# A change to a kernel

A Trainium2 kernel in raw Bass. Each change is traced through the code before it is run; then its result is given, and at the end why.

## The inputs

The reference program's inputs, by name, type and shape:

~~~text
x: float32 [8, 64, 64, 96]
L0_conv_in_proj_w: float32 [384, 96]
L0_conv_conv_w: float32 [192, 1, 3, 3]
L0_conv_conv_b: float32 [192]
L0_conv_x_proj_w: float32 [4, 38, 192]
L0_conv_dt_proj_w: float32 [4, 192, 6]
L0_conv_dt_proj_b: float32 [4, 192]
L0_conv_A_logs: float32 [768, 16]
L0_conv_Ds: float32 [768]
L0_conv_ln_g: float32 [192]
L0_conv_ln_b: float32 [192]
L0_conv_out_proj_w: float32 [96, 192]
L1_conv_W1: float32 [384, 96]
L1_conv_b1: float32 [384]
L1_conv_W2: float32 [96, 384]
L1_conv_b2: float32 [96]
L1_conv_coef: float32 [384, 3]
~~~

## The kernel

This version passes the check below. Parts that the changes do not touch are left out, as marked.

~~~python
from contextlib import ExitStack
import numpy as np
import concourse.bass as bass
from concourse import mybir
ALU = mybir.AluOpType
ACT = mybir.ActivationFunctionType
AX = mybir.AxisListType
F32 = mybir.dt.float32
F32R = mybir.dt.float32r
NB = 8
HW = 64
L = HW * HW
C = 96
ND = 192
NS = 16
NK = 4
NR = 6
HID = 384
PADW = HW + 2
TC = 1024
NCH = L // TC
NG = 4
NJ = 3
class Queue:
    def __init__(self, sem):
        self.sem = sem
        self.n = 0
        self.items = []
        self.waited = {}
    def wait(self, *marks):
        for m in marks:
            if m is None:
                continue
            sem, count = m
            if self.waited.get(sem.num, 0) < count:
                self.waited[sem.num] = count
                self.items.append((0, sem, count))
    def op(self, fn, *marks):
        self.wait(*marks)
        self.n += 1
        self.items.append((1, fn, self.sem, 1))
        return (self.sem, self.n)
    def emit(self, eng):
        for it in self.items:
            if it[0] == 0:
                eng.wait_ge(it[1], it[2])
            elif it[0] == 2:
                eng.preload_act_table_set("natural_log_exp_and_others")
            else:
                it[1](eng).then_inc(it[2], it[3])
class DmaRing:
    def __init__(self, queue, sems):
        self.queue = queue
        self.sems = sems
        self.counts = [0] * len(sems)
        self.i = 0
    def dma(self, out, in_, *marks):
        k = self.i % len(self.sems)
        self.i += 1
        if self.counts[k]:
            self.queue.wait((self.sems[k], self.counts[k]))
        self.queue.wait(*marks)
        self.counts[k] += 16
        self.queue.items.append((1, lambda e: e.dma_start(out, in_), self.sems[k], 16))
        return (self.sems[k], self.counts[k])
    def drain(self):
        for s, c in zip(self.sems, self.counts):
            if c:
                self.queue.wait((s, c))
class Phase:
    def __init__(self, nc, ctx, name):
        def sem(x):
            return ctx.enter_context(nc.semaphore(f"{name}_{x}"))
        self.nc = nc
        self.pe, self.ve, self.ac, self.po, self.sp = (Queue(sem(x)) for x in ("pe", "ve", "ac", "po", "sp"))
        self.ld = DmaRing(self.sp, [sem(f"ld{i}") for i in range(6)])
        self.st = DmaRing(self.sp, [sem(f"st{i}") for i in range(6)])
    def run(self):
        self.ld.drain()
        self.st.drain()
        with self.nc.Block() as block:
            @block.sync
            def _(e):
                self.sp.emit(e)
            @block.tensor
            def _(e):
                self.pe.emit(e)
            @block.vector
            def _(e):
                self.ve.emit(e)
            @block.scalar
            def _(e):
                self.ac.emit(e)
            @block.gpsimd
            def _(e):
                self.po.emit(e)
def pre_phase(nc, P, T, S):
    win, cwr, cb, gmat, eps = (T(n, s) for n, s in (
        ("win", [C, 2 * ND]), ("cwr", [C, 9, ND]), ("cb", [C, 2]), ("gmat", [C, C]), ("eps", [C, 1])))
    wtap = T("wtap", [C, 9, ND])
    m_w = [P.ld.dma(win[:], S["winT"]), P.ld.dma(cwr[:], S["cwr"]), P.ld.dma(cb[:], S["cb"]),
           P.ld.dma(gmat[:], S["gmat"])]
    m_eps = P.ve.op(lambda e: e.memset(eps[:], 1e-5))
    m_tap = None
    for t in range(9):
        m_tap = P.ve.op(lambda e, t=t: e.tensor_tensor(wtap[:, t, :], win[:, 0:ND], cwr[:, t, :], ALU.mult), *m_w)
    xt = [T(f"xt{i}", [C, L]) for i in range(2)]
    xp = [T(f"xp{i}", [C, PADW, PADW]) for i in range(2)]
    xs = [T(f"xs{i}", [C, 2048]) for i in range(4)]
    st = T("st", [C, 8, 6])
    mv = T("mv", [C, 8])
    ps = S["psum"]
    m_pad = [P.po.op(lambda e, i=i: e.memset(xp[i][:], 0.0)) for i in range(2)]
    xt_free = [None, None]
    xp_free = [None, None]
    ps_free = [None] * 8
    xs_free = [None] * 4
    mv_free = None
    pi = xi = 0
    for b in range(NB):
        s = b % 2
        m_x = P.ld.dma(xt[s][:], S["xT"][b], xt_free[s])
        for i in range(8):
            m = P.ve.op(lambda e, i=i, s=s: e.bn_stats(st[:, i, :], xt[s][:, i * 512:(i + 1) * 512]), m_x)
        m = P.ve.op(lambda e: e.bn_aggr(mv[:, 0:2], st[:].rearrange("p a b -> p (a b)")), m, mv_free)
        m = P.ve.op(lambda e: e.scalar_tensor_tensor(mv[:, 1:2], mv[:, 0:1], mv[:, 0:1], mv[:, 1:2], ALU.mult, ALU.add), m)
        g = pi % 8
        pi += 1
        m = P.pe.op(lambda e, g=g: e.matmul(ps[g][0:C, 0:2], gmat[:], mv[:, 0:2], start=True, stop=True),
                    m, m_w[3], ps_free[g])
        m = ps_free[g] = P.ve.op(lambda e, g=g: e.tensor_copy(mv[:, 2:4], ps[g][0:C, 0:2]), m)
        m = P.ve.op(lambda e: e.scalar_tensor_tensor(mv[:, 4:5], mv[:, 2:3], mv[:, 2:3], mv[:, 3:4], ALU.mult, ALU.subtract), m)
        m = P.ac.op(lambda e: e.activation(mv[:, 5:6], mv[:, 4:5], ACT.Ln, bias=eps[:], scale=-1.0), m, m_eps)
        m = P.ac.op(lambda e: e.activation(mv[:, 6:7], mv[:, 5:6], ACT.Exp, scale=-0.5), m)
        m = P.ve.op(lambda e: e.scalar_tensor_tensor(mv[:, 7:8], mv[:, 2:3], -1.0, mv[:, 6:7], ALU.mult, ALU.mult), m)
        m_n = P.ac.op(lambda e, s=s: e.activation(
            xp[s][:, 1:HW + 1, 1:HW + 1], xt[s][:].rearrange("p (h w) -> p h w", w=HW),
            ACT.Identity, bias=mv[:, 7:8], scale=mv[:, 6:7]), m, m_pad[s], xp_free[s])
        xt_free[s] = m_n
        mv_free = m_n
        for q in range(2):
            for kind in range(2):
                for half in range(2):
                    x = xi % 4
                    xi += 1
                    for r in range(4):
                        h0 = (q * 4 + r) * 8
                        g = pi % 8
                        pi += 1
                        def mm(e, g=g, s=s, h0=h0, half=half, kind=kind):
                            if kind == 1:
                                return e.matmul(ps[g][0:C, :], win[:, ND + half * C:ND + (half + 1) * C],
                                                xp[s][:, h0 + 1:h0 + 9, 1:HW + 1], start=True, stop=True)
                            for t in range(9):
                                i = e.matmul(ps[g][0:C, :], wtap[:, t, half * C:(half + 1) * C],
                                             xp[s][:, h0 + t // 3:h0 + t // 3 + 8, t % 3:t % 3 + HW],
                                             start=(t == 0), stop=(t == 8))
                            return i
                        m = P.pe.op(mm, m_n, m_tap, ps_free[g])
                        if r == 0:
                            P.ac.wait(xs_free[x])
                        bias = cb[:, half:half + 1] if kind == 0 else 0.0
                        m = ps_free[g] = P.ac.op(lambda e, g=g, x=x, r=r, bias=bias: e.activation(
                            xs[x][:, r * 512:(r + 1) * 512], ps[g][0:C, :], ACT.Silu, bias=bias), m, *m_w)
                        last_pe = (P.pe.sem, P.pe.n)
                    dst = S["xa"] if kind == 0 else S["sz"]
                    xs_free[x] = P.st.dma(dst[b, half, :, q * 2048:(q + 1) * 2048], xs[x][:], m)
        xp_free[s] = last_pe
    P.run()
def scan_phase(nc, P, T, S):
    wx = T("wx", [C, NK, 2, C])
    dtw = T("dtw", [38, NK * ND])
    dtb = T("dtb", [C, NK * 2])
    ndtb = T("ndtb", [C, NK * 2])
    ds = T("ds", [C, 2, NK])
    dsum = T("dsum", [C, 2])
    c20 = T("c20", [C, 1])
    am = T("am", [128, NK * 2 * NJ * NG])
    selbf = T("selbf", [C, 8, 128])
    selb = T("selb", [C, 8, 128], F32R)
    seld = T("seld", [C, NJ, 128])
    sely = T("sely", [128, 32])
    m_c = [P.ld.dma(wx[:], S["wx"]), P.ld.dma(dtw[32:38, :], S["dtw"]), P.ld.dma(dtb[:], S["dtb"]),
           P.ld.dma(ds[:], S["ds"]), P.ld.dma(am[:], S["alog"]), P.ld.dma(selbf[:], S["selb"]),
           P.ld.dma(seld[:], S["seld"]), P.ld.dma(sely[:], S["sely"])]
    P.ac.items.append((2,))
    m = P.ac.op(lambda e: e.activation(am[:], am[:], ACT.Exp), *m_c)
    m_am = P.ac.op(lambda e: e.mul(am[:], am[:], -1.0), m)
    m_sel = P.ve.op(lambda e: e.tensor_copy(selb[:], selbf[:]), *m_c)
    m_c20 = P.ve.op(lambda e: e.memset(c20[:], 20.0))
    m_nb = P.ve.op(lambda e: e.tensor_scalar(ndtb[:], dtb[:], -1.0, 20.0, ALU.mult, ALU.add))
    m_ds = P.ve.op(lambda e: e.tensor_reduce(dsum[:], ds[:], AX.X, ALU.add))
    u = T("u", [C, 2, L])
    ya = T("ya", [C, 2, L])
    rep = T("rep", [128, NG, 2, TC])
    NRING = 4
    dlr = T("dlr", [128, NRING, TC])
    dur = T("dur", [128, NRING, TC])
    NE, NH, NC_ = 3, 3, 4
    E = T("E", [128, NE, TC])
    H = T("H", [128, NH, TC])
    HC = T("HC", [128, NC_, TC])
    dl = T("dl", [C, TC])
    dlu = T("dlu", [C, TC])
    sx = T("sx", [C, TC], F32R)
    dts = T("dts", [38, TC])
    car = T("car", [128, 2 * NJ * NG])
    psum = S["psumall"]
    stage = [psum[:, 0:1024], psum[:, 1024:2048]]
    dbu = psum[:, 2048:3072]
    yps = psum[:, 3072:4096]
    free = {}
    stage_n = [0]
    def view(t, k, half, t0):
        if k % 2 == 0:
            return t[:, half, t0:t0 + TC]
        return t[:, half, :].rearrange("p (h w) -> p w h", w=HW)[:, t0 // HW:(t0 + TC) // HW, :]
    def viewn(t, k, half, t0, n):
        if k % 2 == 0:
            return t[:, half, t0:t0 + n]
        return t[:, half, :].rearrange("p (h w) -> p w h", w=HW)[:, t0 // HW:(t0 + n) // HW, :]
    def shaped(ap, k):
        return ap if k % 2 == 0 else ap.rearrange("p (w h) -> p w h", h=HW)
    def next_stage():
        i = stage_n[0] % 2
        stage_n[0] += 1
        return i, free.get(("stage", i))
    steps = [(b, k, ci, half) for b in range(NB) for k in range(NK) for ci in range(NCH) for half in range(2)]
    m_u = {}
    m_yinit = {}
    ring_n = [0]
    rep_ready = {}
    rep_used = {}
    slots = {}
    last_u_read = [None]
    u_reads = []
    def t_of(k, ci):
        return TC * (ci if k < 2 else NCH - 1 - ci)
    def load_u(b):
        m_u[b] = [P.ld.dma(u[:, h, :], S["xa"][b, h], *u_reads) for h in range(2)]
    def prep(n):
        b, k, ci, half = steps[n]
        t0 = t_of(k, ci)
        st = {}
        def xproj():
            i, fr = next_stage()
            def mm(e):
                for sub in range(2):
                    for h in range(2):
                        r = e.matmul(stage[i][0:C, sub * 512:(sub + 1) * 512], wx[:, k, h, :],
                                     viewn(u, k, h, t0 + sub * 512, 512), start=(h == 0), stop=(h == 1))
                return r
            m = P.pe.op(mm, fr, *m_u[b], *m_c)
            u_reads.append(m)
            md = P.ac.op(lambda e: e.copy(dts[32:38, :], stage[i][32:38, :]), m, free.get("dts"))
            ms = P.ac.op(lambda e: e.copy(sx[:], stage[i][0:C, :]), m, free.get("sx"))
            mv = P.ve.op(lambda e: e.tensor_tensor(sx[64:96, :], stage[i][64:96, :], sx[64:96, :], ALU.subtract), ms, md)
            free[("stage", i)] = mv
            st_sx[0] = mv
            st_dts[0] = md
        def reps(g):
            def f():
                for c in range(2):
                    i, fr = next_stage()
                    def mm(e, i=i, c=c):
                        for sub in range(2):
                            r = e.matmul(stage[i][:, sub * 512:(sub + 1) * 512], selb[:, 2 * g + c, :],
                                         sx[:, sub * 512:(sub + 1) * 512], start=True, stop=True)
                        return r
                    m = P.pe.op(mm, fr, st_sx[0], m_sel)
                    free["sx"] = m
                    mr = P.ac.op(lambda e, i=i, c=c: e.copy(rep[:, g, c, :], stage[i][:]), m,
                                 rep_used.get((g, c)))
                    free[("stage", i)] = mr
                    rep_ready[(g, c)] = mr
            return f
        def dt():
            i, fr = next_stage()
            def mm(e):
                for sub in range(2):
                    r = e.matmul(stage[i][0:C, sub * 512:(sub + 1) * 512],
                                 dtw[32:38, k * ND + half * C:k * ND + (half + 1) * C],
                                 dts[32:38, sub * 512:(sub + 1) * 512], start=True, stop=True)
                return r
            m = P.pe.op(mm, fr, st_dts[0], *m_c)
            free["dts"] = m
            kk = k * 2 + half
            m1 = P.ac.op(lambda e: e.activation(dlu[:], stage[i][0:C, :], ACT.Relu, bias=ndtb[:, kk:kk + 1], scale=-1.0),
                         m, free.get("dlu"), m_nb)
            m1 = P.ac.op(lambda e: e.activation(dlu[:], dlu[:], ACT.Exp, bias=c20[:], scale=-1.0), m1, m_c20)
            m1 = P.ac.op(lambda e: e.activation(dlu[:], dlu[:], ACT.Ln, bias=1.0), m1)
            st["ln"] = m1
            st["i"] = i
        def dlm():
            i = st["i"]
            kk = k * 2 + half
            m = P.ve.op(lambda e: e.scalar_tensor_tensor(dl[:], stage[i][0:C, :], dtb[:, kk:kk + 1], dlu[:], ALU.add, ALU.max),
                        st["ln"], free.get("dl"))
            free[("stage", i)] = m
            st["dl"] = m
        def dlum():
            m = P.po.op(lambda e: e.tensor_tensor(shaped(dlu[:], k), shaped(dl[:], k), view(u, k, half, t0), ALU.mult),
                        st["dl"], *m_u[b])
            u_reads.append(m)
            st["dlu"] = m
        def bc(j):
            def f():
                r = ring_n[0] % NRING
                ring_n[0] += 1
                slots[(n, j)] = r
                for (src, dst, key, mk) in ((dl, dlr, "dl", st["dl"]), (dlu, dur, "dlu", st["dlu"])):
                    i, fr = next_stage()
                    def mm(e, i=i, src=src):
                        for sub in range(2):
                            x = e.matmul(stage[i][:, sub * 512:(sub + 1) * 512], seld[:, j, :],
                                         src[:, sub * 512:(sub + 1) * 512], start=True, stop=True)
                        return x
                    m = P.pe.op(mm, fr, mk)
                    free[key] = m
                    ma = P.ac.op(lambda e, i=i, dst=dst: e.copy(dst[:, r, :], stage[i][:]), m,
                                 free.get((key, "ring", r)))
                    free[("stage", i)] = ma
                    slots[(n, j, key)] = ma
            return f
        parts = [[] for _ in range(12)]
        if half == 0:
            parts[0].append(xproj)
        parts[1].append(dt)
        parts[3].append(dlm)
        parts[4].append(dlum)
        parts[7].append(bc(0))
        parts[9].append(bc(1))
        parts[10].append(bc(2))
        if half == 0:
            parts[3].append(reps(0))
            parts[6].append(reps(1))
            parts[8].append(reps(2))
            parts[11].append(reps(3))
        return parts
    st_sx = [None]
    st_dts = [None]
    def unit(n, g, j, un):
        b, k, ci, half = steps[n]
        r = slots[(n, j)]
        ae = ((k * 2 + half) * NJ + j) * NG + g
        cc = (half * NJ + j) * NG + g
        e_, h_, c_ = un % NE, un % NH, un % NC_
        m_e = P.ac.op(lambda e: e.activation(E[:, e_, :], dlr[:, r, :], ACT.Exp, scale=am[:, ae:ae + 1]),
                      slots[(n, j, "dl")], free.get(("E", e_)), m_am)
        if g == NG - 1:
            free[("dl", "ring", r)] = m_e
        m = P.ve.op(lambda e: e.tensor_tensor(dbu, dur[:, r, :], rep[:, g, 0, :], ALU.mult),
                    slots[(n, j, "dlu")], rep_ready[(g, 0)], free.get("dbu"))
        if g == NG - 1:
            free[("dlu", "ring", r)] = m
        rep_used[(g, 0)] = m
        init = 0.0 if ci == 0 else car[:, cc:cc + 1]
        if k < 2:
            def scan(e):
                return e.tensor_tensor_scan(H[:, h_, :], E[:, e_, :], dbu, init, ALU.mult, ALU.add)
            last = TC - 1
        else:
            def scan(e):
                return e.tensor_tensor_scan(H[:, h_, ::-1], E[:, e_, ::-1], dbu[:, ::-1], init, ALU.mult, ALU.add)
            last = 0
        m_h = P.ve.op(scan, m, m_e, free.get(("H", h_)), free.get(("Hcar", h_)), free.get(("car", cc)))
        free["dbu"] = m_h
        free[("E", e_)] = m_h
        free[("HH", h_)] = m_h
        m_p = P.po.op(lambda e: e.tensor_tensor(HC[:, c_, :], H[:, h_, :], rep[:, g, 1, :], ALU.mult),
                      m_h, rep_ready[(g, 1)], free.get(("HC", c_)))
        rep_used[(g, 1)] = m_p
        free[("H", h_)] = m_p
        if ci < NCH - 1:
            carries.append((h_, cc, last, m_h))
        group.append((c_, j, m_p))
        if j == NJ - 1:
            items = list(group)
            group.clear()
            def mm(e, items=items):
                for sub in range(2):
                    for (c, jj, _) in items:
                        x = e.matmul(yps[32 * jj:32 * jj + 32, sub * 512:(sub + 1) * 512], sely[:],
                                     HC[:, c, sub * 512:(sub + 1) * 512], start=(g == 0), stop=(g == NG - 1))
                return x
            m = P.pe.op(mm, m_p, free.get("yps") if g == 0 else None)
            for (c, _, _) in items:
                free[("HC", c)] = m
            free["ydone"] = m
    group = []
    carries = []
    def carry():
        while carries:
            h_, cc, last, m_h = carries.pop(0)
            m = P.ac.op(lambda e, h_=h_, cc=cc, last=last: e.copy(car[:, cc:cc + 1], H[:, h_, last:last + 1]), m_h)
            free[("car", cc)] = m
            free[("Hcar", h_)] = m
    def yadd(n, done):
        b, k, ci, half = steps[n]
        t0 = t_of(k, ci)
        m = P.ve.op(lambda e: e.tensor_tensor(view(ya, k, half, t0), view(ya, k, half, t0), shaped(yps[0:C, :], k), ALU.add),
                    done, *m_yinit[b])
        free["yps"] = m
        return m
    load_u(0)
    for part in prep(0):
        for f in part:
            f()
    un = 0
    m_out = []
    pend = None
    for n, (b, k, ci, half) in enumerate(steps):
        nxt = prep(n + 1) if n + 1 < len(steps) and steps[n + 1][0] == b else None
        first = (k, ci, half) == (0, 0, 0)
        for x in range(12):
            g, j = divmod(x, NJ)
            unit(n, g, j, un)
            un += 1
            if x == 1 and pend is not None:
                pend()
                pend = None
            if first and x == 2:
                m_yinit[b] = [P.ac.op(lambda e, h=h: e.activation(ya[:, h, :], u[:, h, :], ACT.Copy, scale=dsum[:, h:h + 1]),
                                      *m_u[b], *m_out, m_ds) for h in range(2)]
                u_reads.extend(m_yinit[b])
            if nxt:
                for f in nxt[x]:
                    f()
            if len(carries) > 1 or (carries and x == 11):
                keep = [] if x == 11 else [carries.pop()]
                carry()
                carries.extend(keep)
        last_of_b = (k, ci, half) == (NK - 1, NCH - 1, 1)
        if last_of_b:
            m = yadd(n, free["ydone"])
            m_out = [P.st.dma(S["ya"][b, h], ya[:, h, :], m) for h in range(2)]
            if b + 1 < NB:
                load_u(b + 1)
                u_reads.clear()
                for part in prep(n + 1):
                    for f in part:
                        f()
        else:
            pend = lambda n=n, done=free["ydone"]: yadd(n, done)
    P.run()
def post_phase(nc, P, T, S):
    jm = T("jm", [C, C])
    lng = T("lng", [C, 2])
    lnb = T("lnb", [C, 2])
    eps = T("eps2", [C, 1])
    wo = T("wo", [C, 2, C])
    w1t = T("w1t", [C, HID])
    w1n = T("w1n", [128, 3, C])
# ... lines 454 to 463 left out
    mt = T("mt", [C, C])
    m_c = [P.ld.dma(a[:], S[n]) for a, n in ((jm, "jmat"), (lng, "lng"), (lnb, "lnb"), (wo, "woT"), (w1t, "w1T"),
                                             (w1n, "w1n"), (b1, "b1"), (w2t, "w2T"), (co, "coef"), (b2, "b2"),
                                             (ut, "upT"), (dn, "dnT"), (g2, "gmat2"))]
    m_k = [P.ve.op(lambda e: e.memset(eps[:], 1e-5)), P.ve.op(lambda e: e.memset(one[:], 1.0))]
    for m3 in range(3):
        m_k.append(P.ve.op(lambda e, m3=m3: e.tensor_scalar(w2s[:, m3, :], w2t[:, m3, :], co[:, m3, 2:3], None, ALU.mult), *m_c))
        m_k.append(P.ve.op(lambda e, m3=m3: e.tensor_scalar(w2c[:, m3, :], w2t[:, m3, :], co[:, m3, 1:2], None, ALU.mult)))
    ps = S["psum"]
    ps_free = [None] * 8
    pi = [0]
    def bank():
        g = pi[0] % 8
        pi[0] += 1
        return g, ps_free[g]
    g, fr = bank()
    def mm(e, g=g):
        for m3 in range(3):
            x = e.matmul(ps[g][0:C, 0:C], w1n[:, m3, :], w2c[:, m3, :], start=(m3 == 0), stop=(m3 == 2))
        return x
    m = P.pe.op(mm, *m_k, *m_c)
    m_mt = ps_free[g] = P.ve.op(lambda e, g=g: e.tensor_copy(mt[:], ps[g][0:C, 0:C]), m)
    y = T("y", [C, 2, L])
# ... lines 487 to 501 left out
    free = {}
    flip = [0]
    def evac(fn_a, fn_v, *marks):
        flip[0] += 1
        if flip[0] % 2:
            return P.ac.op(fn_a, *marks)
        return P.ve.op(fn_v, *marks)
    def copy2(dst, src, *marks):
        return evac(lambda e: e.copy(dst, src), lambda e: e.tensor_copy(dst, src), *marks)
    for b in range(NB):
        m_y = [P.ld.dma(y[:, h, :], S["ya"][b, h], free.get("y")) for h in range(2)]
        m_x1 = P.ld.dma(x1[:].rearrange("p w c -> p (w c)"), S["xh"][b], free.get("x1"))
        m_yd = None
        for q in range(8):
            s = q % 2
            sl = slice(q * 512, (q + 1) * 512)
            m_z = [P.ld.dma(sz[:, s, h, :], S["sz"][b, h, :, sl], free.get(("sz", s))) for h in range(2)]
            g, fr = bank()
            def mm(e, g=g, sl=sl):
                for h in range(2):
                    x = e.matmul(ps[g][0:C, :], jm[:], y[:, h, sl], start=(h == 0), stop=(h == 1))
                return x
            m = P.pe.op(mm, fr, *m_y, *m_c)
            for h in range(2):
                m = P.ve.op(lambda e, g=g, h=h, sl=sl: e.tensor_tensor(y[:, h, sl], y[:, h, sl], ps[g][0:C, :], ALU.subtract), m)
            ps_free[g] = m
            m = P.ac.op(lambda e, s=s, sl=sl: e.activation(sq[:, s, :, :], y[:, :, sl], ACT.Square), m, free.get(("sq", s)))
            g, fr = bank()
            def mm2(e, g=g, s=s):
                for h in range(2):
                    x = e.matmul(ps[g][0:C, :], jm[:], sq[:, s, h, :], start=(h == 0), stop=(h == 1))
                return x
            m = free[("sq", s)] = P.pe.op(mm2, fr, m)
            m = P.ac.op(lambda e, g=g, s=s: e.activation(rs[:, s, :], ps[g][0:C, :], ACT.Ln, bias=eps[:]), m, *m_k,
                        free.get(("rs", s)))
            ps_free[g] = m
            m = P.ac.op(lambda e, s=s: e.activation(rs[:, s, :], rs[:, s, :], ACT.Exp, scale=-0.5), m)
            for h in range(2):
                mh = P.ve.op(lambda e, h=h, s=s, sl=sl: e.tensor_tensor(y[:, h, sl], y[:, h, sl], rs[:, s, :], ALU.mult), m)
            free[("rs", s)] = mh
            for h in range(2):
                m = P.ac.op(lambda e, h=h, sl=sl: e.activation(y[:, h, sl], y[:, h, sl], ACT.Identity,
                                                               bias=lnb[:, h:h + 1], scale=lng[:, h:h + 1]), mh)
            for h in range(2):
                m_yd = P.po.op(lambda e, h=h, s=s, sl=sl: e.tensor_tensor(y[:, h, sl], y[:, h, sl], sz[:, s, h, :], ALU.mult),
                               m, *m_z)
            free[("sz", s)] = m_yd
        yv = y[:].rearrange("p a (h w) -> p a w h", w=HW)
        for w0 in range(0, HW, 4):
            g, fr = bank()
            def mm(e, g=g, w0=w0):
                for w in range(4):
                    for h in range(2):
                        x = e.matmul(ps[g][0:64, w * C:(w + 1) * C], yv[:, h, w0 + w, :], wo[:, h, :],
                                     start=(h == 0), stop=(h == 1))
                return x
            m = P.pe.op(mm, fr, m_yd)
            free["y"] = m
            m = ps_free[g] = P.ve.op(lambda e, g=g, w0=w0: e.tensor_tensor(
                x1[:, w0:w0 + 4, :], x1[:, w0:w0 + 4, :],
                ps[g][0:64, 0:4 * C].rearrange("p (w c) -> p w c", c=C), ALU.add), m, m_x1)
        m_x = m
        xsq = t1[0:64, 0:HW * C].rearrange("p (w c) -> p w c", c=C)
        ma = P.ac.op(lambda e: e.activation(xsq, x1[:], ACT.Square), m_x, free.get("t1"))
        m1 = P.ve.op(lambda e: e.tensor_reduce(s12[:, 0, :], x1[:].rearrange("p w c -> p c w"), AX.X, ALU.add), m_x,
                     free.get("s12"))
        m2 = P.ve.op(lambda e: e.tensor_reduce(s12[:, 1, :], xsq.rearrange("p w c -> p c w"), AX.X, ALU.add), ma)
        m_t1 = m2
        g, fr = bank()
        def mm(e, g=g):
            for i in range(2):
                x = e.matmul(ps[g][0:C, i:i + 1], s12[:, i, :], one[:, 0:1], start=True, stop=True)
            return x
        m = free["s12"] = P.pe.op(mm, fr, m1, m2)
        m = ps_free[g] = P.ve.op(lambda e, g=g: e.tensor_copy(cm[:, 0:2], ps[g][0:C, 0:2]), m, free.get("cm"))
        g, fr = bank()
        m = P.pe.op(lambda e, g=g: e.matmul(ps[g][0:C, 0:2], g2[:], cm[:, 0:2], start=True, stop=True), fr, m)
# ... lines 579 to 585 left out
        g, fr = bank()
        def mm(e, g=g):
            for i in range(3):
                x = e.matmul(ps[g][:, i:i + 1], w1t[:, i * 128:(i + 1) * 128], cm[:, 7:8], start=True, stop=True)
            return x
# ... lines 591 to 594 left out
        g, fr = bank()
        def mm(e, g=g):
            for i in range(3):
                x = e.matmul(ps[g][0:1, 0:C], vv[:, i:i + 1], w2t[:, i, :], start=(i == 0), stop=(i == 2))
            return x
# ... lines 600 to 603 left out
            def mm(e, g=g, c0=c0):
                for i in range(4):
                    x = e.matmul(ps[g][0:64, i * 128:(i + 1) * 128], x1[:, :, c0 + i], ut[:], start=True, stop=True)
                return x
# ... lines 608 to 616 left out
            def mm(e, g=g, h0=h0):
                for i in range(4):
                    x = e.matmul(ps[g][0:C, i * 128:(i + 1) * 128], t1v[:, :, h0 + i], ut[:], start=True, stop=True)
                return x
# ... lines 621 to 634 left out
            def mm(e, g=g, q=q, hh=hh):
                for i in range(4):
                    for m3 in range(3):
                        e.matmul(ps[g][:, i * C:(i + 1) * C], hs[:, hh, m3, i * 128:(i + 1) * 128], w2s[:, m3, :],
                                 start=(m3 == 0), stop=False)
                    x = e.matmul(ps[g][:, i * C:(i + 1) * C], xu[:, q % 3, i * 128:(i + 1) * 128], mts[:],
                                 start=False, stop=True)
                return x
# ... lines 643 to 649 left out
            def mm(e, g=g, c0=c0):
                for i in range(8):
                    x = e.matmul(ps[g][:, i * 64:(i + 1) * 64], t2[:, :, c0 + i], dn[:], start=True, stop=True)
                return x
# ... lines 654 to 658 left out
            def mm(e, g=g, c0=c0):
                e.matmul(ps[g][0:64, :], dn[:], t3[:, c0 * 64:(c0 + 8) * 64], start=True, stop=False)
                return e.matmul(ps[g][0:64, :], one[0:1, :], cr[0:1, c0:c0 + 8].unsqueeze(2).to_broadcast([1, 8, 64]),
                                start=False, stop=True)
# ... lines 663 to 669 left out
CONSTS = ["gmat", "gmat2", "jmat", "selb", "seld", "sely", "upT", "dnT"]
def build_program(nc, S):
    with ExitStack() as top:
        psum = top.enter_context(nc.psum_tensor("psum", [128, 4096], F32))
        S["psumall"] = psum
        S["psum"] = [psum[:, i * 512:(i + 1) * 512] for i in range(8)]
        for name, shape in (("xa", [NB, 2, C, L]), ("sz", [NB, 2, C, L]), ("ya", [NB, 2, C, L])):
            S[name] = nc.dram_tensor(f"scr_{name}", shape, F32, kind="Internal").ap()
        for name, phase in (("pre", pre_phase), ("scan", scan_phase), ("post", post_phase)):
            with ExitStack() as ctx:
                def T(n, shape, dt=F32):
                    return ctx.enter_context(nc.sbuf_tensor(n, shape, dt))
                phase(nc, Phase(nc, ctx, name), T, S)
# ... lines 683 to 687 left out
    selb = np.zeros((C, 8, 128), f)
# ... lines 689 to 693 left out
    seld = np.zeros((C, 3, 128), f)
# ... lines 695 to 698 left out
    def mask(edge):
        r = np.ones(128)
        r[33:96] = 0
        r[32] = r[96] = edge
        return r
    def operator(edge):
        return np.real(np.fft.ifft(np.fft.fft(np.eye(128), axis=0) * mask(edge)[:, None], axis=0))
# ... lines 706 to 741 left out
def kernel(**inputs):
# ... lines 743 to 747 left out
    arrays, S = {}, {}
    for name, a in data.items():
        arrays[f"in_{name}"] = a
        S[name] = nc.dram_tensor(f"in_{name}", a.shape, mybir.dt.from_np(a.dtype), kind="ExternalInput").ap()
    S["out"] = nc.dram_tensor("out_0_dram", (NB, HW, HW * C), F32, kind="ExternalOutput").ap()
# ... lines 753 to 756 left out
~~~

## The check

Each version is built for the chip and then run in the instruction-level simulator with its race detector on. The run must end, and the outputs must be finite and agree with the reference within bounds. A version can fail by a data race, a semaphore race, a deadlock, NaN or inf, wrong values, a read of memory that it has not written, or a refusal by the build. The simulator fills memory that was never written with NaN and refuses most reads of bytes that still belong to an earlier tile. The race detector takes semaphore waits and drains, with what follows from them, as order. Queue order serves between TensorE's matmuls and transposes, except in the row-tile case below; on another engine it does not order a compute instruction's write after an earlier compute instruction's read, whatever the distance. It also counts as data races, when nothing orders them, two engines on one PSUM bank and 32-partition quadrant, reads included; two matmuls from different row tiles of one tiling mode into one bank and quadrant; and two Pool instructions in which different Q7 cores both read or both write the same 16 partitions, the cores being counted from each operand's start partition. A wait on an engine's compute instruction covers its earlier compute instructions. Most reads of SBUF or PSUM bytes last written under another tensor's name are refused, padding included.

## Change 1, to the kernel above

~~~diff
--- before.py
+++ after.py
@@ -21,6 +21,16 @@
 NCH = L // TC
 NG = 4
 NJ = 3
+YLAG = 3
+FILL = ["x_pe", "x_ac", "x_ve", "dt_pe", "dt_ac", "dt_ve", "dt_po", "rep0_pe", "rep0_ac", "bc0_pe", "bc0_ac",
+        "bc1_pe", "bc1_ac", "bc2_pe", "bc2_ac", "rep1_pe", "rep1_ac"]
+PLAN_NEW_CHUNK = [(0, "x_pe"), (1, "x_ac"), (2, "x_ve dt_pe"), (3, "dt_ac"), (4, "dt_ve dt_po"), (6, "rep0_pe"),
+                  (7, "rep0_ac bc0_pe"), (8, "bc0_ac"), (9, "rep1_pe"), (10, "rep1_ac bc1_pe"),
+                  (11, "bc1_ac bc2_pe"), (12, "bc2_ac rep2_pe"), (13, "rep2_ac"), (15, "rep3_pe"), (16, "rep3_ac")]
+PLAN_SAME_CHUNK = [(4, "dt_pe"), (5, "dt_ac"), (6, "dt_ve dt_po"), (8, "bc0_pe"), (9, "bc0_ac"),
+                   (10, "bc1_pe"), (11, "bc1_ac bc2_pe"), (12, "bc2_ac")]
+PLAN_NEXT_IMAGE = [(7, "x_pe"), (8, "x_ac"), (9, "x_ve dt_pe"), (10, "dt_ac"), (11, "dt_ve dt_po rep0_pe rep0_ac bc0_pe bc0_ac bc1_pe bc1_ac bc2_pe"),
+                   (12, "bc2_ac rep1_pe"), (13, "rep1_ac rep2_pe"), (14, "rep2_ac"), (15, "rep3_pe"), (16, "rep3_ac")]
 class Queue:
     def __init__(self, sem):
         self.sem = sem
@@ -176,27 +186,27 @@
     dsum = T("dsum", [C, 2])
     c20 = T("c20", [C, 1])
     am = T("am", [128, NK * 2 * NJ * NG])
-    selbf = T("selbf", [C, 8, 128])
     selb = T("selb", [C, 8, 128], F32R)
     seld = T("seld", [C, NJ, 128])
     sely = T("sely", [128, 32])
+    rep = T("rep", [128, NG, 2, TC])
+    selbf = rep[0:C, 0, 0, :].rearrange("p (a b) -> p a b", b=128)
     m_c = [P.ld.dma(wx[:], S["wx"]), P.ld.dma(dtw[32:38, :], S["dtw"]), P.ld.dma(dtb[:], S["dtb"]),
-           P.ld.dma(ds[:], S["ds"]), P.ld.dma(am[:], S["alog"]), P.ld.dma(selbf[:], S["selb"]),
+           P.ld.dma(ds[:], S["ds"]), P.ld.dma(am[:], S["alog"]), P.ld.dma(selbf, S["selb"]),
            P.ld.dma(seld[:], S["seld"]), P.ld.dma(sely[:], S["sely"])]
     P.ac.items.append((2,))
     m = P.ac.op(lambda e: e.activation(am[:], am[:], ACT.Exp), *m_c)
     m_am = P.ac.op(lambda e: e.mul(am[:], am[:], -1.0), m)
-    m_sel = P.ve.op(lambda e: e.tensor_copy(selb[:], selbf[:]), *m_c)
+    m_sel = P.ve.op(lambda e: e.tensor_copy(selb[:], selbf), *m_c)
     m_c20 = P.ve.op(lambda e: e.memset(c20[:], 20.0))
     m_nb = P.ve.op(lambda e: e.tensor_scalar(ndtb[:], dtb[:], -1.0, 20.0, ALU.mult, ALU.add))
     m_ds = P.ve.op(lambda e: e.tensor_reduce(dsum[:], ds[:], AX.X, ALU.add))
     u = T("u", [C, 2, L])
     ya = T("ya", [C, 2, L])
-    rep = T("rep", [128, NG, 2, TC])
     NRING = 4
     dlr = T("dlr", [128, NRING, TC])
     dur = T("dur", [128, NRING, TC])
-    NE, NH, NC_ = 3, 3, 4
+    NE, NH, NC_ = 3, 3, 6
     E = T("E", [128, NE, TC])
     H = T("H", [128, NH, TC])
     HC = T("HC", [128, NC_, TC])
@@ -210,7 +220,7 @@
     dbu = psum[:, 2048:3072]
     yps = psum[:, 3072:4096]
     free = {}
-    stage_n = [0]
+    stage_idle = [0, 1]
     def view(t, k, half, t0):
         if k % 2 == 0:
             return t[:, half, t0:t0 + TC]
@@ -222,17 +232,18 @@
     def shaped(ap, k):
         return ap if k % 2 == 0 else ap.rearrange("p (w h) -> p w h", h=HW)
     def next_stage():
-        i = stage_n[0] % 2
-        stage_n[0] += 1
+        i = stage_idle.pop(0)
         return i, free.get(("stage", i))
+    def stage_done(i, m):
+        stage_idle.append(i)
+        free[("stage", i)] = m
     steps = [(b, k, ci, half) for b in range(NB) for k in range(NK) for ci in range(NCH) for half in range(2)]
     m_u = {}
     m_yinit = {}
     ring_n = [0]
     rep_ready = {}
-    rep_used = {}
+    rep_used = {(0, 0): m_sel}
     slots = {}
-    last_u_read = [None]
     u_reads = []
     def t_of(k, ci):
         return TC * (ci if k < 2 else NCH - 1 - ci)
@@ -242,7 +253,8 @@
         b, k, ci, half = steps[n]
         t0 = t_of(k, ci)
         st = {}
-        def xproj():
+        kk = k * 2 + half
+        def x_pe():
             i, fr = next_stage()
             def mm(e):
                 for sub in range(2):
@@ -250,31 +262,36 @@
                         r = e.matmul(stage[i][0:C, sub * 512:(sub + 1) * 512], wx[:, k, h, :],
                                      viewn(u, k, h, t0 + sub * 512, 512), start=(h == 0), stop=(h == 1))
                 return r
-            m = P.pe.op(mm, fr, *m_u[b], *m_c)
-            u_reads.append(m)
-            md = P.ac.op(lambda e: e.copy(dts[32:38, :], stage[i][32:38, :]), m, free.get("dts"))
-            ms = P.ac.op(lambda e: e.copy(sx[:], stage[i][0:C, :]), m, free.get("sx"))
-            mv = P.ve.op(lambda e: e.tensor_tensor(sx[64:96, :], stage[i][64:96, :], sx[64:96, :], ALU.subtract), ms, md)
-            free[("stage", i)] = mv
-            st_sx[0] = mv
-            st_dts[0] = md
-        def reps(g):
-            def f():
-                for c in range(2):
-                    i, fr = next_stage()
-                    def mm(e, i=i, c=c):
-                        for sub in range(2):
-                            r = e.matmul(stage[i][:, sub * 512:(sub + 1) * 512], selb[:, 2 * g + c, :],
-                                         sx[:, sub * 512:(sub + 1) * 512], start=True, stop=True)
-                        return r
-                    m = P.pe.op(mm, fr, st_sx[0], m_sel)
-                    free["sx"] = m
-                    mr = P.ac.op(lambda e, i=i, c=c: e.copy(rep[:, g, c, :], stage[i][:]), m,
-                                 rep_used.get((g, c)))
-                    free[("stage", i)] = mr
-                    rep_ready[(g, c)] = mr
-            return f
-        def dt():
+            st["x"] = i, P.pe.op(mm, fr, *m_u[b], *m_c)
+            u_reads.append(st["x"][1])
+        def x_ac():
+            i, m = st["x"]
+            st_x["dts"] = P.ac.op(lambda e: e.copy(dts[32:38, :], stage[i][32:38, :]), m, free.get("dts"))
+            st["sx"] = P.ac.op(lambda e: e.copy(sx[:], stage[i][0:C, :]), m, free.get("sx"))
+        def x_ve():
+            i, _ = st["x"]
+            m = P.ve.op(lambda e: e.tensor_tensor(sx[64:96, :], stage[i][64:96, :], sx[64:96, :], ALU.subtract),
+                        st["sx"], st_x["dts"])
+            st_x["sx"] = m
+            stage_done(i, m)
+        def rep_pe(g):
+            for c in range(2):
+                i, fr = next_stage()
+                def mm(e, i=i, c=c):
+                    for sub in range(2):
+                        r = e.matmul(stage[i][:, sub * 512:(sub + 1) * 512], selb[:, 2 * g + c, :],
+                                     sx[:, sub * 512:(sub + 1) * 512], start=True, stop=True)
+                    return r
+                m = P.pe.op(mm, fr, st_x["sx"], m_sel)
+                free["sx"] = m
+                st[("rep", g, c)] = i, m
+        def rep_ac(g):
+            for c in range(2):
+                i, m = st[("rep", g, c)]
+                mr = P.ac.op(lambda e, i=i, c=c: e.copy(rep[:, g, c, :], stage[i][:]), m, rep_used.get((g, c)))
+                rep_ready[(g, c)] = mr
+                stage_done(i, mr)
+        def dt_pe():
             i, fr = next_stage()
             def mm(e):
                 for sub in range(2):
@@ -282,63 +299,52 @@
                                  dtw[32:38, k * ND + half * C:k * ND + (half + 1) * C],
                                  dts[32:38, sub * 512:(sub + 1) * 512], start=True, stop=True)
                 return r
-            m = P.pe.op(mm, fr, st_dts[0], *m_c)
-            free["dts"] = m
-            kk = k * 2 + half
-            m1 = P.ac.op(lambda e: e.activation(dlu[:], stage[i][0:C, :], ACT.Relu, bias=ndtb[:, kk:kk + 1], scale=-1.0),
-                         m, free.get("dlu"), m_nb)
-            m1 = P.ac.op(lambda e: e.activation(dlu[:], dlu[:], ACT.Exp, bias=c20[:], scale=-1.0), m1, m_c20)
-            m1 = P.ac.op(lambda e: e.activation(dlu[:], dlu[:], ACT.Ln, bias=1.0), m1)
-            st["ln"] = m1
-            st["i"] = i
-        def dlm():
-            i = st["i"]
-            kk = k * 2 + half
-            m = P.ve.op(lambda e: e.scalar_tensor_tensor(dl[:], stage[i][0:C, :], dtb[:, kk:kk + 1], dlu[:], ALU.add, ALU.max),
-                        st["ln"], free.get("dl"))
-            free[("stage", i)] = m
+            free["dts"] = m = P.pe.op(mm, fr, st_x["dts"], *m_c)
+            st["dt"] = i, m
+        def dt_ac():
+            i, m = st["dt"]
+            m = P.ac.op(lambda e: e.activation(dlu[:], stage[i][0:C, :], ACT.Relu, bias=ndtb[:, kk:kk + 1], scale=-1.0),
+                        m, free.get("dlu"), m_nb)
+            m = P.ac.op(lambda e: e.activation(dlu[:], dlu[:], ACT.Exp, bias=c20[:], scale=-1.0), m, m_c20)
+            st["ln"] = P.ac.op(lambda e: e.activation(dlu[:], dlu[:], ACT.Ln, bias=1.0), m)
+        def dt_ve():
+            i, _ = st["dt"]
+            m = P.ve.op(lambda e: e.scalar_tensor_tensor(dl[:], stage[i][0:C, :], dtb[:, kk:kk + 1], dlu[:],
+                                                         ALU.add, ALU.max), st["ln"], free.get("dl"))
             st["dl"] = m
-        def dlum():
-            m = P.po.op(lambda e: e.tensor_tensor(shaped(dlu[:], k), shaped(dl[:], k), view(u, k, half, t0), ALU.mult),
-                        st["dl"], *m_u[b])
-            u_reads.append(m)
-            st["dlu"] = m
-        def bc(j):
-            def f():
-                r = ring_n[0] % NRING
-                ring_n[0] += 1
-                slots[(n, j)] = r
-                for (src, dst, key, mk) in ((dl, dlr, "dl", st["dl"]), (dlu, dur, "dlu", st["dlu"])):
-                    i, fr = next_stage()
-                    def mm(e, i=i, src=src):
-                        for sub in range(2):
-                            x = e.matmul(stage[i][:, sub * 512:(sub + 1) * 512], seld[:, j, :],
-                                         src[:, sub * 512:(sub + 1) * 512], start=True, stop=True)
-                        return x
-                    m = P.pe.op(mm, fr, mk)
-                    free[key] = m
-                    ma = P.ac.op(lambda e, i=i, dst=dst: e.copy(dst[:, r, :], stage[i][:]), m,
-                                 free.get((key, "ring", r)))
-                    free[("stage", i)] = ma
-                    slots[(n, j, key)] = ma
-            return f
-        parts = [[] for _ in range(12)]
-        if half == 0:
-            parts[0].append(xproj)
-        parts[1].append(dt)
-        parts[3].append(dlm)
-        parts[4].append(dlum)
-        parts[7].append(bc(0))
-        parts[9].append(bc(1))
-        parts[10].append(bc(2))
-        if half == 0:
-            parts[3].append(reps(0))
-            parts[6].append(reps(1))
-            parts[8].append(reps(2))
-            parts[11].append(reps(3))
-        return parts
-    st_sx = [None]
-    st_dts = [None]
+            stage_done(i, m)
+        def dt_po():
+            st["dlu"] = P.po.op(lambda e: e.tensor_tensor(shaped(dlu[:], k), shaped(dl[:], k), view(u, k, half, t0),
+                                                          ALU.mult), st["dl"], *m_u[b])
+            u_reads.append(st["dlu"])
+        def bc_pe(j):
+            for (src, key) in ((dl, "dl"), (dlu, "dlu")):
+                i, fr = next_stage()
+                def mm(e, i=i, src=src):
+                    for sub in range(2):
+                        x = e.matmul(stage[i][:, sub * 512:(sub + 1) * 512], seld[:, j, :],
+                                     src[:, sub * 512:(sub + 1) * 512], start=True, stop=True)
+                    return x
+                free[key] = m = P.pe.op(mm, fr, st[key])
+                st[("bc", j, key)] = i, m
+        def bc_ac(j):
+            r = ring_n[0] % NRING
+            ring_n[0] += 1
+            slots[(n, j)] = r
+            for (dst, key) in ((dlr, "dl"), (dur, "dlu")):
+                i, m = st[("bc", j, key)]
+                ma = P.ac.op(lambda e, i=i, dst=dst: e.copy(dst[:, r, :], stage[i][:]), m, free.get((key, "ring", r)))
+                slots[(n, j, key)] = ma
+                stage_done(i, ma)
+        fs = {"x_pe": x_pe, "x_ac": x_ac, "x_ve": x_ve, "dt_pe": dt_pe, "dt_ac": dt_ac, "dt_ve": dt_ve, "dt_po": dt_po}
+        for j in range(NJ):
+            fs[f"bc{j}_pe"] = lambda j=j: bc_pe(j)
+            fs[f"bc{j}_ac"] = lambda j=j: bc_ac(j)
+        for g in range(NG):
+            fs[f"rep{g}_pe"] = lambda g=g: rep_pe(g)
+            fs[f"rep{g}_ac"] = lambda g=g: rep_ac(g)
+        return fs
+    st_x = {}
     def unit(n, g, j, un):
         b, k, ci, half = steps[n]
         r = slots[(n, j)]
@@ -366,82 +372,81 @@
         m_h = P.ve.op(scan, m, m_e, free.get(("H", h_)), free.get(("Hcar", h_)), free.get(("car", cc)))
         free["dbu"] = m_h
         free[("E", e_)] = m_h
-        free[("HH", h_)] = m_h
         m_p = P.po.op(lambda e: e.tensor_tensor(HC[:, c_, :], H[:, h_, :], rep[:, g, 1, :], ALU.mult),
                       m_h, rep_ready[(g, 1)], free.get(("HC", c_)))
         rep_used[(g, 1)] = m_p
         free[("H", h_)] = m_p
+        def carry():
+            free[("car", cc)] = free[("Hcar", h_)] = P.ac.op(
+                lambda e: e.copy(car[:, cc:cc + 1], H[:, h_, last:last + 1]), m_h)
         if ci < NCH - 1:
-            carries.append((h_, cc, last, m_h))
+            at(un + 2, carry)
         group.append((c_, j, m_p))
         if j == NJ - 1:
             items = list(group)
             group.clear()
-            def mm(e, items=items):
+            def mm(e):
                 for sub in range(2):
                     for (c, jj, _) in items:
                         x = e.matmul(yps[32 * jj:32 * jj + 32, sub * 512:(sub + 1) * 512], sely[:],
                                      HC[:, c, sub * 512:(sub + 1) * 512], start=(g == 0), stop=(g == NG - 1))
                 return x
-            m = P.pe.op(mm, m_p, free.get("yps") if g == 0 else None)
-            for (c, _, _) in items:
-                free[("HC", c)] = m
-            free["ydone"] = m
+            def ysum():
+                m = P.pe.op(mm, m_p, free.get("yps") if g == 0 else None)
+                for (c, _, _) in items:
+                    free[("HC", c)] = m
+                free["ydone"] = m
+            at(un + YLAG, ysum)
     group = []
-    carries = []
-    def carry():
-        while carries:
-            h_, cc, last, m_h = carries.pop(0)
-            m = P.ac.op(lambda e, h_=h_, cc=cc, last=last: e.copy(car[:, cc:cc + 1], H[:, h_, last:last + 1]), m_h)
-            free[("car", cc)] = m
-            free[("Hcar", h_)] = m
-    def yadd(n, done):
+    events = {}
+    def at(when, fn):
+        events.setdefault(when, []).append(fn)
+    def yadd(n):
         b, k, ci, half = steps[n]
         t0 = t_of(k, ci)
-        m = P.ve.op(lambda e: e.tensor_tensor(view(ya, k, half, t0), view(ya, k, half, t0), shaped(yps[0:C, :], k), ALU.add),
-                    done, *m_yinit[b])
-        free["yps"] = m
-        return m
+        free["yps"] = P.ve.op(lambda e: e.tensor_tensor(view(ya, k, half, t0), view(ya, k, half, t0),
+                                                        shaped(yps[0:C, :], k), ALU.add), free["ydone"], *m_yinit[b])
+        if (k, ci, half) == (NK - 1, NCH - 1, 1):
+            m_out[b] = [P.st.dma(S["ya"][b, h], ya[:, h, :], free["yps"]) for h in range(2)]
+    def yinit(b, h, q):
+        sl = slice(q * 1024, (q + 1) * 1024)
+        m = P.ac.op(lambda e: e.activation(ya[:, h, sl], u[:, h, sl], ACT.Copy, scale=dsum[:, h:h + 1]),
+                    *m_u[b], *m_out.get(b - 1, ()), m_ds)
+        m_yinit.setdefault(b, []).append(m)
+        u_reads.append(m)
+    m_out = {}
     load_u(0)
-    for part in prep(0):
-        for f in part:
+    fs = prep(0)
+    for name in FILL:
+        fs[name]()
+    for g in (2, 3):
+        at(3 * g - 6, fs[f"rep{g}_pe"])
+        at(3 * g - 5, fs[f"rep{g}_ac"])
+    un = 0
+    for n, (b, k, ci, half) in enumerate(steps):
+        if (k, ci, half) == (0, 0, 0):
+            for i in range(8):
+                at(un + 11 + i // 2, lambda b=b, i=i: yinit(b, i % 2, i // 2))
+        at(un + 12 + 4, lambda n=n: yadd(n))
+        if n + 1 < len(steps):
+            nb, _, _, nh = steps[n + 1]
+            fs = prep(n + 1)
+            if nb != b:
+                u_done = list(u_reads)
+                u_reads.clear()
+                m_u[nb] = [P.ld.dma(u[:, h, :], S["xa"][nb, h], *u_done) for h in range(2)]
+            plan = PLAN_NEXT_IMAGE if nb != b else PLAN_NEW_CHUNK if nh == 0 else PLAN_SAME_CHUNK
+            for x, names in plan:
+                for name in names.split():
+                    at(un + x, fs[name])
+        for x in range(12):
+            unit(n, x // NJ, x % NJ, un)
+            for f in events.pop(un, ()):
+                f()
+            un += 1
+    while events:
+        for f in events.pop(min(events)):
             f()
-    un = 0
-    m_out = []
-    pend = None
-    for n, (b, k, ci, half) in enumerate(steps):
-        nxt = prep(n + 1) if n + 1 < len(steps) and steps[n + 1][0] == b else None
-        first = (k, ci, half) == (0, 0, 0)
-        for x in range(12):
-            g, j = divmod(x, NJ)
-            unit(n, g, j, un)
-            un += 1
-            if x == 1 and pend is not None:
-                pend()
-                pend = None
-            if first and x == 2:
-                m_yinit[b] = [P.ac.op(lambda e, h=h: e.activation(ya[:, h, :], u[:, h, :], ACT.Copy, scale=dsum[:, h:h + 1]),
-                                      *m_u[b], *m_out, m_ds) for h in range(2)]
-                u_reads.extend(m_yinit[b])
-            if nxt:
-                for f in nxt[x]:
-                    f()
-            if len(carries) > 1 or (carries and x == 11):
-                keep = [] if x == 11 else [carries.pop()]
-                carry()
-                carries.extend(keep)
-        last_of_b = (k, ci, half) == (NK - 1, NCH - 1, 1)
-        if last_of_b:
-            m = yadd(n, free["ydone"])
-            m_out = [P.st.dma(S["ya"][b, h], ya[:, h, :], m) for h in range(2)]
-            if b + 1 < NB:
-                load_u(b + 1)
-                u_reads.clear()
-                for part in prep(n + 1):
-                    for f in part:
-                        f()
-        else:
-            pend = lambda n=n, done=free["ydone"]: yadd(n, done)
     P.run()
 def post_phase(nc, P, T, S):
     jm = T("jm", [C, C])
~~~

### Trace

1. Hunks in order.
 - Constants: `YLAG = 3`, `FILL`, three plans.
 - Setup: `selbf` stops being a tensor and becomes a view of `rep[0:C, 0, 0, :]`; `NC_` goes from 4 to 6.
 - `stage_n` becomes the list `stage_idle`, over PSUM banks 0-1 and 2-3.
 - `rep_used` is seeded with `m_sel`.
 - `prep` is split into `_pe`, `_ac`, `_ve`, `_po` pieces sharing `st`, with `st_x` for `sx` and `dts`.
 - `unit`: the carry is postponed to `un + 2` and the y matmul to `un + YLAG`.
 - `yadd` moves to `un + 16` and includes the store; `yinit` becomes 8 pieces; the `u` load for the next image moves to the start of an image's last step; an event table drives everything.

2. Space, in bytes per partition. `wx` 3072, `dtw` 3072, `dtb`, `ndtb`, `ds`, `dsum`, `c20` together 108, `am` 384, `selb` 4096, `seld` 1536, `sely` 128: 12396. `rep`, `u`, `ya` at 32768 each: 110700. `dlr` and `dur` at 16384 each: 143468. `E` and `H` at 12288 each: 168044. `HC` 6*4096 = 24576: 192620. `dl`, `dlu`, `sx`, `dts` at 4096 each: 209004. `car` 96: 209100. The Trainium skill's SBUF page gives about 208 KiB usable, so about 3.7 KB remain, enough for small padding. The growth is 8192 - 4096.

3. The `selbf` view has 1024 elements = 8*128, on partitions 0-95. Its DMA writes it under the name `rep`; `m_sel` waits on `*m_c` and reads it. Could `rep0_ac` overwrite it before that read? Its c = 0 copy waits on `rep_used.get((0, 0))`, which is `m_sel`, and c = 1 writes other bytes. Partitions 96-127 are first written by the full copy of `stage[i][:]`, before any unit reads them. Closed.

4. Can `stage_idle.pop(0)` meet an empty list? `FILL` pairs each acquire with its release. At un 0 `rep2_pe` takes both, un 1 frees both; un 3 and 4 do the same for rep3. Events at un 4 hold `rep3_ac` before `dt_pe`, being registered first. SAME: `dt_pe` 4, `dt_ve` 6, bc0 8-9, bc1 10-11, bc2 11-12; within 11, `bc1_ac` precedes `bc2_pe`.
 NEW: its offset 0 is the previous plan's 12, where `bc2_ac` was registered earlier, so `x_pe` finds slots. At 2, `x_ve` releases before `dt_pe`; rep0 6-7, bc0 7-8, rep1 9-10, bc1 10-11, bc2 11-12, rep2 12-13, rep3 15-16. The following SAME `dt_pe` falls at 16, after `rep3_ac`.
 NEXT_IMAGE: x 7-9, dt 9-11, then alternating pairs in 11, bc2 to 12, rep1 12-13, rep2 13-14, rep3 15-16. Never empty.

5. Is a released stage really finished? For dt the release mark is the VE `dt_ve`, which waits on `st["ln"]`, itself chained by waits to the Relu that read the stage on ACT. For x, the VE subtract waits on both ACT copies. For rep and bc the release is the only reader. The next PE writer waits on `fr`, which also orders bank use and different row tiles (`dts[32:38]` against K = 96).

6. Are pieces traced before their consumer? A unit is traced before events of the same un. SAME gives `bc0_ac` at 9, `bc1_ac` 11, `bc2_ac` 12, for units at 12, 13, 14. NEXT_IMAGE gives bc0 and bc1 at 11, bc2 at 12. Replicas: rep1 at 13 for un 15, rep2 at 13 or 14 for un 18, rep3 at 16 for un 21. None is late.

7. Is anything overwritten too early in trace order? In an odd step, `rep0_ac` at 7 follows units 0-2, `rep1_ac` at 10 follows 3-5, `rep2_ac` at 13 follows 6-8, `rep3_ac` at 16 follows 9-11. Their `rep_used` marks, VE for c = 0 and Pool for c = 1, are the last readers and cover earlier ones.
 Ring of 4: step n uses 3n+j mod 4. Next j = 1 reuses step n's j = 0, last read at unit 9, while `bc1_ac` runs at 11; next j = 2 reuses j = 1, last read at unit 10, while `bc2_ac` runs at 12. The `free` entries exist by then.

8. `sx`: rep3 of a chunk is issued at un 3 of its even step; the next `x_ac` is in the odd step and waits on that PE mark. `dts`: half 1's `dt_pe` at un 4 comes before it too. `dl`: the next `dt_ve` waits on PE bc2; its other reader, Pool `dt_po`, is ordered through PE's wait on `st["dlu"]` and the Relu's wait on `free["dlu"]`. `dlu` passes ACT, VE, Pool, PE, ACT, with a wait at each link. No open hazard in these four.

9. `HC` with six slots: unit un reuses slot of un-6. If un-6 was j = 0, its group ended at un-4 and `ysum` ran at un-1, setting `free[("HC", c)]`; j = 1 gives un-2, j = 2 gives un-3. All are in place when Pool writes. With the old four slots the lag would not have fitted; here it does.

10. `H` and `car`: the carry of unit un is traced at un+2, and unit un+3 is the first to reuse `h_`, seeing `Hcar`. Same `cc` returns 24 units later and sees `car`. The carry's write follows `m_h`, the scan that read the old value. `carry` and `ysum` close over one call's locals, so no late-binding mix arises; `ysum` has its own `m`.

11. `yps`: g = 3 ends at unit base+11, so `ysum` runs at base+14; `yadd` at base+16 reads `free["ydone"]` then. Is it already the next step's mark? Next g = 0 ends at base+14 and sums at base+17, after `yadd` set `free["yps"]`. Successive `yadd`s touching the same `ya` bytes on VE are ordered through that PE wait.

12. `yinit` runs at un 11-14 of an image's first step; `yadd` at 16 waits on all eight marks. The previous image's last `yadd` and its stores are traced at un 4 of that step, so `m_out.get(b - 1)` exists at 11. Each slice of 1024, four by two halves, covers `ya`.

13. The early load of `u`: are all reads of the old image in `u_reads`? It is taken at the start of the last step (half 1); that step's `dt_po` ran at un 6 of the step before, its chunk's `x_pe` earlier still, `yinit` long before. So all are included; new readers wait on `m_u[nb]`.

14. Deadlock: every mark waited on was returned by an operation already appended, so each wait points backwards in trace order on all queues, SP included. Each DMA semaphore is waited to its previous count before reuse. The final `while events` loop emits sums at 14, then `yadd` and stores at 16, before `P.run()` drains. Pool operands all start at partition 0, and no operation changed engine or memory.

15. Forecast: no fault was met. The riskiest access is the lagged `HC` reuse, closed by `at(un + YLAG, ysum)` running no later than un-1 for `NC_` = 6; next is the `selbf` alias, closed by `rep_used = {(0, 0): m_sel}`. The space margin of about 3.7 KB is the main residue of doubt. The version should pass.

Verdict before the run: it passes the check (chance of passing: 88 in 100).

### Result

The version passed the check.

## Why change 1 passed

A near version failed with a data race:

~~~text
PsumBankConflict: PSUM bank conflict (core 0): Activation READ(psum) and the earlier PE WRITE(psum) both use PSUM bank 0, partitions 0-31, and nothing orders them: the earlier instruction is PE instruction #1323 and engine Activation is only synchronized with PE instructions through #1320.
Prior Instruction I-3148 :  PE Matmult out=[dt.float32@psum_set:[[4096, 96], [1, 512]]] in=[dt.float32@dts_set+32768:[[1024, 6], [1, 512]], dt.float32@dtw_set+24672:[[768, 6], [1, 96]]] start_tensor_calc=True stop_tensor_calc=True tile_size=(32, 128) tile_position=(32, 0) 
[cut]
~~~

From that version to this one (the hunks that bear on the fault; 3 others are left out):

~~~diff
--- before.py
+++ after.py
@@ -221,5 +221,5 @@
     yps = psum[:, 3072:4096]
     free = {}
-    stage_n = [0]
+    stage_idle = [0, 1]
     def view(t, k, half, t0):
         if k % 2 == 0:
@@ -233,7 +233,9 @@
         return ap if k % 2 == 0 else ap.rearrange("p (w h) -> p w h", h=HW)
     def next_stage():
-        i = stage_n[0] % 2
-        stage_n[0] += 1
+        i = stage_idle.pop(0)
         return i, free.get(("stage", i))
+    def stage_done(i, m):
+        stage_idle.append(i)
+        free[("stage", i)] = m
     steps = [(b, k, ci, half) for b in range(NB) for k in range(NK) for ci in range(NCH) for half in range(2)]
     m_u = {}
@@ -287,5 +290,6 @@
                 i, m = st[("rep", g, c)]
                 mr = P.ac.op(lambda e, i=i, c=c: e.copy(rep[:, g, c, :], stage[i][:]), m, rep_used.get((g, c)))
-                free[("stage", i)] = rep_ready[(g, c)] = mr
+                rep_ready[(g, c)] = mr
+                stage_done(i, mr)
         def dt_pe():
             i, fr = next_stage()
@@ -415,6 +421,6 @@
         fs[name]()
     for g in (2, 3):
-        at(3 * g - 5, fs[f"rep{g}_pe"])
-        at(3 * g - 4, fs[f"rep{g}_ac"])
+        at(3 * g - 6, fs[f"rep{g}_pe"])
+        at(3 * g - 5, fs[f"rep{g}_ac"])
     un = 0
     for n, (b, k, ci, half) in enumerate(steps):
~~~

The place most easily broken is the stage handover at un 4 of the first step. `rep3_pe` takes both stages, and `(4, "dt_pe")` of step 1 needs one. With `at(3 * g - 5, fs[f"rep{g}_ac"])`, `rep3_ac` lands on un 4 too. It was registered before the plan, so `stage_done` has set `free[("stage", i)]` before `dt_pe` calls `next_stage`, and the matmul waits on the copy that read the stage.

The near version put `rep3_pe` at 4 and `rep3_ac` at 5, with `stage_n[0] % 2`. By count, 16 stages are handed out before `dt_pe`, so it gets stage 0, which rep3's c = 0 still holds, and a mark no newer than rep2's copy. The message agrees. Its `dtw_set+24672` is 32*768 + 96, that is k = 0, half = 1, and its output is in bank 0. The reader is likely rep3's c = 0 copy, synchronized only through #1320 while the dt matmul is #1323.

The deciding rule comes from the code: a stage may be reused only after its release has been traced. The PSUM page and the message make the unordered access a bank conflict. `stage_idle.pop(0)` also makes an early request fail on an empty list, where the counter reused the stage silently (not run).

On a chip. No chip run of this version is shown, and a pass in the simulator leaves that open.

The trace in hindsight. Step 4 decided it: "Events at un 4 hold `rep3_ac` before `dt_pe`, being registered first" names the exact meeting at which the near version raced, and step 5 supplies the wait on `fr`. Recounted, the space total is 209100 bytes with about 3.7 KB left, the `HC` sums run at un-1, un-2 and un-3, and the ring and `yadd` counts hold. Step 15 ranked the `HC` reuse and the `selbf` alias as riskiest, while the near run shows the stage handover was the tight spot. The pass settles the doubt about space for this build. No step rested on left-out lines.

To carry over. When a produce-and-evacuate pair over two PSUM buffers is split into separately scheduled pieces, list every acquire and release by event number, in registration order, and check that each buffer's release mark is recorded before the next acquire reads it.
